# A change to a kernel

A Trainium2 kernel in raw Bass for eight cores. Each change is traced through the code before it is run; then its result is given, and at the end why.

## The inputs

From the reference program:

~~~python
kernel_name = 'mk_recurrent_d1_jaxref_1024_19e06c'
def setup_inputs(seed: int = 0):
    np.random.seed(seed)
    _w = jnp.asarray
    def _L0_attn_setup():
        import jax, jax.numpy as jnp
        import numpy as np
        EMBED_DIM = 1024
        NUM_HEADS = 16
        CONTEXT = 250
        MAX_PERIOD = 10000.0
        HEAD_DIM = EMBED_DIM // NUM_HEADS
        def _apply_rope(q, k):
            B, H, T, D = q.shape
            ds = jnp.arange(D // 2, dtype=jnp.float32)
            freqs = jnp.exp(ds * (-np.log(MAX_PERIOD) * 2.0 / D))
            ts = jnp.arange(T, dtype=jnp.float32)
            ang = ts[:, None] * freqs[None, :]
            cos = jnp.cos(ang)
            sin = jnp.sin(ang)
            def rot(x):
                xr = x.reshape(B, H, T, D // 2, 2)
                xa, xb = (xr[..., 0], xr[..., 1])
                ya = xa * cos - xb * sin
                yb = xa * sin + xb * cos
                return jnp.stack([ya, yb], axis=-1).reshape(B, H, T, D)
            return (rot(q), rot(k))
        key = jax.random.key(seed)
        k1, k2, k3 = jax.random.split(key, 3)
        B, T = (2, 2048)
        query = jax.random.normal(k1, (B, T, EMBED_DIM), jnp.float32)
        in_proj_w = jax.random.normal(k2, (3 * EMBED_DIM, EMBED_DIM), jnp.float32) * EMBED_DIM ** (-0.5)
        out_proj_w = jax.random.normal(k3, (EMBED_DIM, EMBED_DIM), jnp.float32) * EMBED_DIM ** (-0.5)
        return {'query': query, 'in_proj_w': in_proj_w, 'out_proj_w': out_proj_w}
    _L0_attn_in = _L0_attn_setup()
    def _L0_ffn_setup():
        import jax, jax.numpy as jnp
        import numpy as np
        import math
        D_IN = 1024
        FEATURES = (4096, 4096, 1024)
        BATCH, SEQ = (8, 2048)
        def _conn_dense(kernel_bool, x):
            w = jnp.where(kernel_bool, jnp.float32(1.0), jnp.float32(-1.0))
            return x @ w
        key = jax.random.key(seed)
        kx, kk0, kk1, kk2 = jax.random.split(key, 4)
        x = jax.random.normal(kx, (BATCH, SEQ, D_IN), dtype=jnp.float32)
        k0 = jax.random.randint(kk0, (2 * D_IN, FEATURES[0]), 0, 2).astype(jnp.bool_)
        k1 = jax.random.randint(kk1, (FEATURES[0], FEATURES[1]), 0, 2).astype(jnp.bool_)
        k2 = jax.random.randint(kk2, (FEATURES[1], FEATURES[2]), 0, 2).astype(jnp.bool_)
        s0 = jnp.asarray(1.0 / math.sqrt(2 * D_IN), dtype=jnp.float32)
        s1 = jnp.asarray(1.0 / math.sqrt(FEATURES[0]), dtype=jnp.float32)
        s2 = jnp.asarray(1.0 / math.sqrt(FEATURES[1]), dtype=jnp.float32)
        return {'x': x, 'k0': k0, 'k1': k1, 'k2': k2, 's0': s0, 's1': s1, 's2': s2}
    _L0_ffn_in = _L0_ffn_setup()
    _d = {
        "L0_attn_query": _L0_attn_in["query"],
        "L0_attn_in_proj_w": _L0_attn_in["in_proj_w"],
        "L0_attn_out_proj_w": _L0_attn_in["out_proj_w"],
        "L0_ffn_k0": _L0_ffn_in["k0"],
        "L0_ffn_k1": _L0_ffn_in["k1"],
        "L0_ffn_k2": _L0_ffn_in["k2"],
        "L0_ffn_s0": _L0_ffn_in["s0"],
        "L0_ffn_s1": _L0_ffn_in["s1"],
        "L0_ffn_s2": _L0_ffn_in["s2"],
    }
    _x0 = _d["L0_attn_query"]
    _d["L0_attn_query"] = jax.random.normal(jax.random.fold_in(jax.random.key(seed), 1), (8, 2048, 1024), dtype=_x0.dtype)
    del _x0
    return _d
~~~

## The kernel

This version passes the check below. Parts that the changes do not touch are left out, as marked.

~~~python
import numpy as np
import ml_dtypes
import concourse.bass as bass
import concourse.mybir as mybir
from concourse.bass_utils import run_bass_kernel_spmd
F32 = mybir.dt.float32
F16 = mybir.dt.float16
BF16 = mybir.dt.bfloat16
F8 = mybir.dt.float8e4
U8 = mybir.dt.uint8
U16 = mybir.dt.uint16
U32 = mybir.dt.uint32
# ... lines 13 to 16 left out
NB = 4
NEG_BIG = -1.0e30
H2_SCALE = 2.0 ** -10
F1_ORDER = [1, 6, 2, 7, 5, 4, 3]
F2_ORDER = [1, 2, 5, 6, 7, 4, 3]
QUAD = dict(a11=0, a21=1, a12=2, a22=3, s2=4, s3=5, s4=6)
LEFT = {1: "a11", 2: "a12", 3: "s4", 4: "a22", 5: "a21", 6: "s2", 7: "s3"}
# ... lines 24 to 34 stand in the diff
def out_tile(b, n):
    if b == 0:
        return n % 4, n // 4
    return [(0, 0), (1, 0), (2, 1), (3, 1), (2, 0), (3, 0), (0, 1), (1, 1)][n]
def build_nc():
    nc = bass.Bass("TRN2", target_bir_lowering=False, dynamic_dma_scratch_size=4096)
# ... lines 41 to 52 left out
    dw0 = nc.dram_tensor("w0s", [8, 128, 4096], U8, kind="Internal")
# ... lines 54 to 58 left out
    def at(name, shape, dtype, base, off):
        return nc.alloc_sbuf_tensor_at(name, shape, dtype, offset=nc.lookup_mloc(base).addr + off)
# ... lines 61 to 67 left out
    vv = [sbuf(f"v{i}", [128, 1024], BF16) for i in range(6)]
# ... lines 69 to 96 left out
    ps = [nc.alloc_psum_tensor(f"ps{i}", [128, 512], F32) for i in range(8)]
# ... lines 98 to 107 left out
    s_stage = [sem(f"dma_stage{i}") for i in range(4)]
    s_pst = [sem(f"dma_P_store{i}") for i in range(4)]
    s_dst = [sem(f"dma_D_store{i}") for i in range(4)]
# ... lines 111 to 125 left out
    p_qk = sem("pe_qk")
    p_v = sem("pe_v")
# ... lines 128 to 130 left out
    p_op = sem("pe_outproj")
# ... lines 132 to 138 left out
    a_cast = sem("act_cast")
    a_v = sem("act_v")
# ... lines 141 to 158 left out
    v_xn = sem("dve_ln_norm")
    v_d0 = sem("dve_D")
    v_conv = sem("dve_conv")
    v_x3 = sem("dve_X3")
# ... lines 163 to 171 left out
    v_rope = sem("dve_rope")
# ... lines 173 to 185 left out
    def f1_done(b, g, m):
        return 7 * wg(b, g) + F1_ORDER.index(m) + 1
    def f2_done(b, c, m):
        return 7 * wg2(b, 0) + 2 * F2_ORDER.index(m) + c + 1
# ... lines 190 to 218 left out
    def ring_tile(key):
        return ringF[ring[key][0]]
# ... lines 221 to 230 left out
    def wp_tile(kind, j):
        return j % 2 if kind == "qk" else 2 + j % 2
    def wp_row(kind, j):
        return {"qk": j, "v": 8 + j, "wo": 12 + j}[kind]
    q_count, p_stores, p_seen = {}, [0] * 4, {}
    q_loads = [0] * 4
    for b in range(NB):
# ... lines 238 to 248 stand in the diff
            if b:
                q_loads[t] += 1
                q_count[(b, "wo", j)] = q_loads[t]
# ... lines 252 to 258 stand in the diff
        return first[1] if g == 0 else ringP[2]
    def y_tile(g):
        return first[2] if g == 0 else ringP[3]
    def quad(h, name):
        return h[:, QUAD[name] * 4096:(QUAD[name] + 1) * 4096]
    def first_col(b, i):
# ... lines 265 to 269 left out
    def pt_done(b, s):
        c, h = divmod(s, 2)
        return s_pt[c % 2][h], 16 * (4 * b + c // 2 + 1)
    def ring_key_free(key):
        kind = key[0]
        if kind == "a":
            g = key[1]
            return [(p_f0, 4 * g + 4), (s_dst[g % 4], 16 * (g // 4 + 1))]
        if kind == "b":
            return [(v_d0, key[1] + 1)]
# ... lines 280 to 296 left out
    with nc.Block() as block:
        @block.sync
        def _(e):
            held = {}
            def load(key, src):
                slot, _n = ring[key]
                for s, val in held.get(slot, []):
# ... lines 304 to 306 left out
            def load_seq(n):
                key = ring_seq[n]
                if key[0] == "d":
                    if key[1] == 1:
                        e.wait_ge(s_dst[key[2] % 4], 16 * 2)
                    load(key, dw0.ap()[key[2]])
                elif key[0] == "f1":
                    _k, b, g, m = key
                    if m in RAW:
                        load(key, dk1.ap()[g, RAW[m]])
                    else:
                        load(key, dw1.ap()[g, TSUM[m]])
                else:
                    _k, b, m, i = key
                    if m in RAW:
                        load(key, dk2.ap()[RAW[m], i])
                    else:
                        load(key, dw2.ap()[TSUM[m], i])
            def load_r(g, qi):
                load(("r", g, qi), dk1.ap()[g, qi])
            def prob_transpose(b, s):
                c, h = divmod(s, 2)
# ... lines 329 to 333 left out
            def xn_transpose(t):
                e.wait_ge(v_xn, t + 1)
# ... lines 336 to 338 left out
            def load_q(b, kind, j):
                t = WO_TILE[j] if kind == "wo" else wp_tile(kind, j)
                if kind == "qk":
                    if j >= 2:
                        e.wait_ge(p_qk, 16 * b + 2 * (j - 2) + 2)
                    else:
                        e.wait_ge(p_op, 8 * b - (0 if j else 4 if b == 1 else 2))
                elif kind == "v":
                    if j >= 2:
                        e.wait_ge(p_v, 8 * b + 4)
                    else:
                        e.wait_ge(p_op, 8 * b - (0 if j else 4 if b == 1 else 2))
                elif t == 0:
                    e.wait_ge(p_qk, 16 * b + 14)
                elif t == 1:
                    e.wait_ge(p_qk, 16 * b + 16)
                else:
                    e.wait_ge(p_v, 8 * b + 8)
                if b == 1 or b == 2 and kind != "wo":
                    e.wait_ge(s_pst[t], 16 * p_seen[(b, kind, j)])
                if b == 2:
                    e.wait_ge(s_pst[t], 16 * p_stores[t])
                e.dma_start(ringP[t][:].bitcast(BF16), dwb.ap()[wp_row(kind, j)]).then_inc(s_Q[t], 16)
# ... lines 362 to 378 left out
            for g in range(2):
                for qi in (3, 1, 0, 2):
                    load_r(g, qi)
            k2_seq = list(K2_SLOT)
            k2_at = {43: [0], 47: [1], 48: [2], 49: [3], 50: [4], 54: [5], 55: [6], 56: [7]}
# ... lines 384 to 396 stand in the diff
                    g, pos = divmod(t, 7)
                    if b:
                        if t:
                            load_seq(base + 15 + t)
                    elif g < 8:
# ... lines 402 to 414 left out
                    if b == 0:
                        for i in k2_at.get(t, []):
                            load(("k2",) + k2_seq[i], dk2.ap()[k2_seq[i][0], k2_seq[i][1]])
                if b + 1 < NB:
                    load_tables(b + 1)
# ... lines 420 to 431 stand in the diff
                        e.wait_ge(s_t3[i], 16 * 4)
                        e.wait_ge(s_t4[i], 16 * 4)
                    e.wait_ge(s_w2, 16 * 6)
                    e.wait_ge(s_w2a, 16 * 2)
                else:
                    for pos in range(7):
                        if b + 1 < NB and pos == 5:
                            load_q(b + 1, "qk", 0)
                            load_q(b + 1, "v", 0)
                        if b + 1 < NB and pos == 6:
                            load_q(b + 1, "v", 1)
                            load_q(b + 1, "qk", 1)
                        for n in (base + 72 + 2 * pos, base + 73 + 2 * pos):
                            if n < len(ring_seq):
                                load_seq(n)
            for n in range(8):
                tt, fh = out_tile(NB - 1, n)
                e.wait_ge(v_out, 8 * (NB - 1) + n + 1)
                rows = slice((NB - 1) * 512 + tt * 128, (NB - 1) * 512 + (tt + 1) * 128)
# ... lines 451 to 453 left out
                e.wait_ge(s_fin[i], 16 * 2)
        @block.gpsimd
        def _(e):
            for i in range(2):
                e.memset(Pb[i][:], 0.0).then_inc(g_set, 1)
# ... lines 459 to 473 stand in the diff
                t = wp_tile(kind, j)
                e.wait_ge(a_cast, cast_no(b, n))
                e.dma_start(dwb.ap()[wp_row(kind, j)], ringP[t][:].bitcast(BF16)).then_inc(s_pst[t], 16)
            def store_t(g, which):
                if which == 0:
                    e.wait_ge(v_t1, g + 1)
                    e.dma_start(dw1.ap()[g, 0], ring_tile(("r", g, 1))[:]).then_inc(s_t1[g % 2], 16)
# ... lines 481 to 486 left out
                else:
                    e.wait_ge(a_t4, 2 * g + 2)
                    e.dma_start(dw1.ap()[g, 3], ring_tile(("r", g, 2))[:]).then_inc(s_t4[g % 2], 16)
            def load_x(t):
                if t > 4:
                    e.wait_ge(v_xn, t)
                e.dma_start(xb[:], dx.ap()[t * 128:(t + 1) * 128, :]).then_inc(s_x, 16)
            def load_wo(j):
                t = WO_TILE[j]
# ... lines 496 to 506 left out
                e.dma_start(ringP[t][:].bitcast(BF16), dwp.ap()[wp_row("wo", j)]).then_inc(s_P[t], 16)
            def store_w2(w, i):
                if w == 0:
                    e.wait_ge(v_w2, i + 1)
                    e.dma_start(dw2.ap()[0, i], ring_tile(("k2", 1, i))[:]).then_inc(s_w2a, 16)
# ... lines 512 to 518 left out
            def load_ob(b, n):
                tt, fh = out_tile(b, n)
# ... lines 521 to 529 left out
                rows = slice(b * 512 + tt * 128, b * 512 + (tt + 1) * 128)
                e.dma_start(ob[n % 4][:], dx.ap()[rows, fh * 512:fh * 512 + 512]).then_inc(s_ob[n % 4], 16)
            def store_out(b, n):
                tt, fh = out_tile(b, n)
                e.wait_ge(v_out, 8 * b + n + 1)
                rows = slice(b * 512 + tt * 128, b * 512 + (tt + 1) * 128)
                e.dma_start(dout.ap()[rows, fh * 512:fh * 512 + 512], ob[n % 4][:]).then_inc(s_out[n % 4], 16)
            e.dma_start(sc, dsc.ap()).then_inc(s_const, 16)
# ... lines 538 to 553 stand in the diff
            for g in range(8):
                if g == 0:
                    store_t(0, 0)
                if g == 7:
                    load_wo(0)
                store_t(g, 3)
# ... lines 560 to 562 left out
                    store_t(g + 1, 1)
                if g in (0, 2, 4):
                    load_x(5 + g // 2)
            for n in range(4):
                load_ob(0, n)
            for j in (1, 2, 3):
# ... lines 569 to 576 stand in the diff
                    if n < 2:
                        store_w2(0, n)
                        store_w2(2, n)
                    if n % 2:
                        store_w2(1, n // 2)
                        store_w2(3, n // 2)
                    j = n
                    t = WO_TILE[j]
                    e.wait_ge(s_P[t], 16)
# ... lines 586 to 596 stand in the diff
                        load_x(4 * (b + 1) + j)
                for n in range(4):
                    load_ob(b, n)
                for n in range(8):
                    if b + 1 < NB:
                        store_out(b, n)
# ... lines 603 to 605 left out
        def _(e):
# ... lines 607 to 610 left out
            def warm(count):
                for _i in range(count):
                    e.matmul(ps[5][:], Pb[0][:, 0:128], Pb[0][:, 0:512], start=True, stop=True)
            def ln_transposes(t):
                bk = 7 - t % 2
                e.wait_ge(v_xn, t + 1)
# ... lines 617 to 619 left out
                for c in range(8):
                    ins = e.transpose(ps[bk][:].bitcast(F16)[:, c * 128:(c + 1) * 128],
# ... lines 622 to 624 left out
            def f0_unit(b, g, u):
                k = 4 * g + u
                bk = k % 3
                wait_bank(bk)
                if b == 0:
                    key = ("a", g)
                    e.wait_ge(v_d0, g + 1)
                else:
                    key = ("d", b, g)
                    ring_wait(e, key)
                w = ring_tile(key)[:].bitcast(F8)
                for kc in range(8):
                    col = (u * 8 + kc) * 128
                    ins = e.matmul(ps[bk][:], w[:, col:col + 128], xn[:, kc * 512:kc * 512 + 512],
                                   start=kc == 0, stop=kc == 7)
                ins.then_inc(p_f0, 1)
                bank_free[bk] = (a_f0, 32 * b + k + 1)
            def wait_p(b, kind, j):
# ... lines 643 to 649 stand in the diff
                    e.wait_ge(s_Q[t], 16 * q_count[(b, kind, j)])
            def qk_unit(b, g, isk):
                bk = 3 + isk
                wait_bank(bk)
                wait_p(b, "qk", g)
                w = ringP[wp_tile("qk", g)][:].bitcast(BF16)
                for kc in range(8):
                    col = (isk * 8 + kc) * 128
                    ins = e.matmul(ps[bk][:], w[:, col:col + 128], xn[:, kc * 512:kc * 512 + 512],
                                   start=kc == 0, stop=kc == 7)
                ins.then_inc(p_qk, 1)
                bank_free[bk] = (v_rope, 16 * b + 2 * g + isk + 1)
            def v_unit(b, g):
                half, tt = divmod(g, 4)
                bk = 5 + g % 2
                wait_bank(bk)
                wait_p(b, "v", 2 * half)
                wait_p(b, "v", 2 * half + 1)
                for kc in range(8):
                    w = ringP[wp_tile("v", 2 * half + kc // 4)][:].bitcast(BF16)
                    ins = e.matmul(ps[bk][:], xn[:, kc * 512 + tt * 128:kc * 512 + tt * 128 + 128],
                                   w[:, kc % 4 * 512:kc % 4 * 512 + 512], start=kc == 0, stop=kc == 7)
                ins.then_inc(p_v, 1)
# ... lines 673 to 678 stand in the diff
                    f = first_col(b, i)
                    for hh in range(2):
                        bk = 3 + 2 * j + hh
                        wait_bank(bk)
                        o = hh * 64
                        ins = e.matmul(ps[bk][:, f:384],
                                       qT[o:o + 64, c * 512 + i * 128:c * 512 + i * 128 + 128],
                                       kT[o:o + 64, c * 768 + i * 128 + f:c * 768 + i * 128 + 384],
                                       start=True, stop=True)
# ... lines 688 to 693 stand in the diff
                for i in range(4):
                    f = first_col(b, i)
                    for o in range(f, 384, 128):
                        kt = 4 * b + i - 2 + o // 128
                        for hh in range(2):
                            h = 2 * c + hh
                            blk = (i * 2 + hh) * 384 + o
                            ins = e.matmul(ps[7][hh * 64:hh * 64 + 64, i * 128:(i + 1) * 128],
                                           vv[kt % 6][:, h * 64:h * 64 + 64],
# ... lines 703 to 705 left out
            def product(b, g, m):
                w_no = wg(b, g)
                if b == 0:
# ... lines 709 to 712 left out
                    w = {1: first[3] if g == 0 else ring_tile(("r", g, 0)), 2: y_tile(g), 3: ring_tile(("r", g, 3)),
                         4: ring_tile(("r", g, 2)), 5: ring_tile(("r", g, 1)), 6: x2_tile(g), 7: x3_tile(g)}[m]
                else:
# ... lines 716 to 720 left out
                    w = ring_tile(key)
# ... lines 722 to 740 left out
                for fc in range(2):
                    for kc in range(16):
                        col = (fc * 16 + kc) * 128
                        ins = e.matmul(ps[bk][:, fc * 256:fc * 256 + 256], w[:, col:col + 128],
# ... lines 745 to 754 left out
            def product2(b, c, m):
# ... lines 756 to 778 left out
                for kc in range(16):
# ... lines 780 to 785 left out
                    w = ring_tile(key)[:].bitcast(F8)
                    ins = e.matmul(ps[bk][:], a[:, kc * 256 + c * 128:kc * 256 + c * 128 + 128],
# ... lines 788 to 796 left out
            def plain2(n):
                tt, fh = out_tile(0, n)
                th, c = divmod(tt, 2)
                bk = n % 4
                wait_bank(bk)
                for kh in range(2):
# ... lines 803 to 809 left out
                    for kc in range(16):
                        ins = e.matmul(ps[bk][:], a[:, kc * 256 + c * 128:kc * 256 + c * 128 + 128],
# ... lines 812 to 815 left out
            def outproj(b, n):
                tt, fh = out_tile(b, n)
# ... lines 818 to 820 left out
                for j in (2 * fh, 2 * fh + 1):
                    wait_p(b, "wo", j)
                wait_bank(bk)
                for c in range(8):
                    w = ringP[WO_TILE[2 * fh + c // 4]][:].bitcast(BF16)
                    ins = e.matmul(ps[bk][:], qT[:, c * 512 + tt * 128:c * 512 + tt * 128 + 128],
                                   w[:, c % 4 * 512:c % 4 * 512 + 512], start=c == 0, stop=c == 7)
                ins.then_inc(p_op, 1)
# ... lines 829 to 833 left out
                ln_transposes(t)
                if t < 3:
                    warm(6)
            for b in range(NB):
                if b == 0:
# ... lines 839 to 860 stand in the diff
                    product(b, g, F1_ORDER[pos])
                if b == 0:
                    for n in range(8):
                        for k in OP_BEFORE0.get(n, []):
                            outproj(0, k)
                        plain2(n)
                    outproj(0, 7)
                else:
                    for k in range(14):
                        for n in OP_BEFORE.get(k, []):
# ... lines 871 to 873 left out
        def _(e):
# ... lines 875 to 880 left out
            def ln_evict(t):
                e.wait_ge(p_xT, t + 1)
                dst = xn[:].rearrange("p (c n) -> p c n", c=8)[:, :, t * 128:(t + 1) * 128]
                src = ps[7 - t % 2][:].bitcast(F16).rearrange("p (c n) -> p c n", c=8)
                e.copy(dst, src).then_inc(a_xT, 1)
# ... lines 886 to 896 stand in the diff
            def f0_evict(b, g, u):
                k = 4 * g + u
                kh, fc = divmod(u, 2)
                e.wait_ge(p_f0, 32 * b + k + 1)
                if b == 1 and k == 0:
                    e.wait_ge(s_w2, 16 * 6)
                dst = h1[:, 0:16384].rearrange("p (kh th kc n) -> p kh th kc n", kh=2, th=2, kc=16)[:, kh, :, 2 * g + fc]
                e.activation(dst, ps[k % 3][:].rearrange("p (th n) -> p th n", th=2), AF.Relu,
                             scale=sg[:, 0:1]).then_inc(a_f0, 1)
# ... lines 906 to 918 left out
            def av_evict(b, c):
                e.wait_ge(p_av, 8 * b + c + 1)
                e.copy(qT[:, c * 512:(c + 1) * 512], ps[7][:]).then_inc(a_av, 1)
            def h2_part(name, g):
                return quad(h2, name)[:, g * 512:(g + 1) * 512]
            def f1_evict(b, g, m):
                w_no = wg(b, g)
                par = w_no % 2
                if m == 1:
# ... lines 928 to 930 left out
                    e.copy(s1[par][:], ps[0][:]).then_inc(a_s1, 1)
                elif m == 2:
                    e.wait_ge(p_w, f1_done(b, g, 2))
                    e.activation(h2_part("a11", g), ps[0][:], AF.Relu, scale=sg[:, 1:2]).then_inc(a_c11, 1)
# ... lines 935 to 943 left out
            def t_cast(g, which, half):
                cols = slice(half * 2048, half * 2048 + 2048)
                if which == 2:
                    t, s, bias, scale = x2_tile(g), a_t2, 3.0, -2.0
                else:
                    t, s, bias, scale = ring_tile(("r", g, 2)), a_t4, -4.0, 2.0
                e.wait_ge(v_x4, g + 1)
                e.activation(t[:, cols].bitcast(F8), t[:, cols], AF.Copy, bias=bias, scale=scale,
                             saturate=False).then_inc(s, 1)
# ... lines 953 to 957 left out
                e.activation(gb[n % 2][:], src, AF.Silu, scale=fin[:]).then_inc(s, 1)
            e.wait_ge(g_set, 3)
            for t in range(4):
                ln_inv(t)
                if t:
# ... lines 963 to 988 stand in the diff
                    g, pos = divmod(t, 7)
                    s, r = divmod(t, 3)
                    if s < 16 and r < 2:
                        exps(b, s, r)
                    if t % 6 == 3 and t >= 9:
# ... lines 994 to 997 left out
                    if b == 0 and g < 8:
                        if pos < 2:
                            t_cast(g, 4, pos)
                        elif g + 1 < 8:
                            if pos in (4, 5):
                                t_cast(g + 1, 2, pos - 4)
                if b == 0:
                    for n in range(8):
                        e.wait_ge(p_pl, n + 1)
                        silu(0, n, ps[n % 4][:])
                        if n < 4:
                            i, w = divmod(n, 2)
# ... lines 1010 to 1013 left out
                else:
                    for k in range(14):
                        m, c = F2_ORDER[k // 2], k % 2
                        w_no = wg2(b, c)
                        if m == 1:
                            e.wait_ge(p_w, f2_done(b, c, 1))
                            e.wait_ge(a_r21, w_no - 1)
                            e.copy(s1[c][:], ps[3 * c][:]).then_inc(a_s1, 1)
                        elif m == 2:
                            e.wait_ge(p_w, f2_done(b, c, 2))
                            silu(b, c, ps[3 * c][:])
# ... lines 1025 to 1034 left out
        def _(e):
# ... lines 1036 to 1051 left out
            def ln_norm(t, buf):
# ... lines 1053 to 1064 left out
                e.tensor_scalar(dst[:], buf[:], lnst[:, o + 12:o + 13], lnst[:, o + 15:o + 16],
                                op0=ALU.subtract, op1=ALU.mult).then_inc(v_xn, 1)
            def diff(dst, plus2, minus, done):
                mark(e.tensor_tensor(dst.bitcast(U16), plus2.bitcast(U16), minus.bitcast(U16), op=ALU.subtract))
                settle()
                e.tensor_scalar(dst.bitcast(U32), dst.bitcast(U32), 6, None,
                                op0=ALU.logical_shift_left).then_inc(done, 1)
# ... lines 1072 to 1074 left out
            def conv0(g):
                ring_wait(e, ("a", g))
                ring_wait(e, ("b", g))
                a = ring_tile(("a", g))[:]
                b2 = ring_tile(("b", g))[:]
                or2(b2)
                diff(a, b2, a, v_d0)
            def signs(dst, src, done):
                e.tensor_scalar(dst, src, 7, 0xB8B8B8B8, op0=ALU.logical_shift_left,
                                op1=ALU.bitwise_xor).then_inc(done, 1)
            def conv(key):
# ... lines 1086 to 1088 left out
                w = ring_tile(key)[:].bitcast(U32)
                signs(w, w, v_conv)
            def wsum(g, q):
                r = [ring_tile(("r", g, qi))[:] for qi in range(4)]
                x3, x2, y = x3_tile(g)[:], x2_tile(g)[:], y_tile(g)[:]
                if q == 1:
                    ring_wait(e, ("r", g, 3))
                    ring_wait(e, ("r", g, 1))
                    if g == 0:
                        e.wait_ge(a_cast, 9)
                    elif g <= 2:
                        e.wait_ge(p_qk, 16)
                        e.wait_ge(s_pst[g % 2], 16)
                    if g >= 3:
                        e.wait_ge(p_w, f1_done(0, g - 2, 7))
                        e.wait_ge(s_t3[g % 2], 16 * (g // 2))
                    or2(r[1])
                    e.tensor_tensor(x3.bitcast(U16), r[1].bitcast(U16), r[3].bitcast(U16),
                                    op=ALU.subtract).then_inc(v_x3, 1)
                elif q == 2:
                    ring_wait(e, ("r", g, 0))
                    if g == 0:
                        e.wait_ge(a_cast, 10)
                    if g == 1:
                        e.wait_ge(p_v, 8)
                        e.wait_ge(s_pst[2], 16)
                    if g >= 2:
                        e.wait_ge(p_w, f1_done(0, g - 1, 6))
                        e.wait_ge(s_t2, 16 * g)
                    e.wait_ge(v_x3, g + 1)
                    e.tensor_tensor(x2.bitcast(U16), x3.bitcast(U16), r[0].bitcast(U16),
                                    op=ALU.subtract).then_inc(v_x2, 1)
                    e.wait_ge(v_x2, g + 1)
                    e.tensor_scalar(x3.bitcast(U32), x3.bitcast(U32), 6, None,
                                    op0=ALU.logical_shift_left).then_inc(v_t3, 1)
                elif q == 3:
                    ring_wait(e, ("r", g, 2))
                    if g == 0:
                        e.wait_ge(a_cast, 11)
                    if g == 1:
                        e.wait_ge(s_pst[3], 16)
                    if g >= 2:
                        e.wait_ge(p_w, f1_done(0, g - 1, 2))
                    signs(y.bitcast(U32), r[2].bitcast(U32), v_y)
                    e.wait_ge(v_y, g + 1)
                    e.tensor_tensor(r[2].bitcast(U16), r[2].bitcast(U16), x2.bitcast(U16),
                                    op=ALU.add).then_inc(v_x4, 1)
                elif q == 4:
                    diff(r[1], r[1], r[0], v_t1)
                elif q == 5:
                    if g == 0:
                        e.wait_ge(a_cast, 12)
# ... lines 1141 to 1146 left out
            def rope(b, g, isk):
                n = 16 * b + 2 * g + isk
                dst = kT[:, g * 768 + 256:g * 768 + 768] if isk else qT[:, g * 512:(g + 1) * 512]
                bank = ps[3 + isk]
                sw, tr = swp[n % 2], rtr[n % 2]
                e.wait_ge(p_qk, n + 1)
                if n >= 2:
                    e.wait_ge(v_rope, n - 1)
                mark(e.stream_shuffle(sw[:], bank[:], swmask))
                mark(e.tensor_mul(tr[:], bank[:], cosb[:]))
                e.wait_ge(v_own, own - 1)
                mark(e.tensor_mul(sw[:], sw[:], sinb[:]))
                settle()
                e.tensor_add(dst, tr[:], sw[:]).then_inc(v_rope, 1)
            def h1_sums(b, g):
                cols = slice(g * 512, (g + 1) * 512)
                a11, a21, a12, a22, t2, t3, t4 = [quad(h1, n)[:, cols]
                                                  for n in ("a11", "a21", "a12", "a22", "s2", "s3", "s4")]
                e.wait_ge(a_f0, 32 * b + 4 * g + 4)
                if b == 1 and g == 0:
                    e.wait_ge(s_w2, 16 * 6)
                mark(e.tensor_sub(t3, a11, a21))
                settle()
                mark(e.tensor_add(a21, a21, a22))
                settle()
                mark(e.tensor_sub(t2, a21, a11))
                settle()
                e.tensor_sub(t4, t2, a12).then_inc(v_h1, 1)
# ... lines 1175 to 1200 left out
            def combine(b, w_no, m, bk, done):
                par = w_no % 2
                e.wait_ge(p_w, done)
                if m == 6:
# ... lines 1205 to 1207 left out
                    e.tensor_add(s2[par][:], s1[par][:], ps[bk + 1][:]).then_inc(d_s2, 1)
                elif m == 7:
                    if w_no >= 2:
                        e.wait_ge(a_r22, w_no - 1)
                    e.tensor_add(s3[par][:], s1[par][:], ps[bk + 1][:]).then_inc(d_s3, 1)
                elif m == 5:
                    e.wait_ge(d_s3, w_no + 1)
                    e.tensor_sub(s3[par][:], s3[par][:], ps[bk + 2][:]).then_inc(d_c22, 1)
                elif m == 4:
                    e.tensor_add(s1[par][:], s1[par][:], ps[bk + 1][:]).then_inc(d_c21, 1)
                elif m == 3:
                    e.tensor_sub(s2[par][:], s2[par][:], ps[bk + 2][:]).then_inc(d_c12, 1)
            def rowmax(b, s, j):
# ... lines 1221 to 1225 left out
                for hh in range(2):
                    e.wait_ge(p_sc, 2 * n + hh + 1)
                    col = 2 * (n % 4) + hh
                    e.tensor_tensor_reduce(Tb[n % 2][:, hh * 384 + f:hh * 384 + 384], ps[3 + 2 * j + hh][:, f:384],
# ... lines 1230 to 1244 left out
            def finish(b, n):
# ... lines 1246 to 1248 left out
                e.wait_ge(p_op, gn + 1)
                e.tensor_mul(gb[n % 2][:], gb[n % 2][:], ps[6 + n % 2][:]).then_inc(v_mul, 1)
# ... lines 1251 to 1253 left out
            def w2_conv(j):
                qi, area, m = [(0, "a11", 1), (2, "a12", 2), (1, "s2", 6), (3, "s3", 7)][j]
                e.wait_ge(p_w, f1_done(0, 7, m))
                for i in range(2):
                    ring_wait(e, ("k2", qi, i))
                    ins = e.tensor_scalar(quad(h1, area)[:, i * 2048:(i + 1) * 2048].bitcast(U32),
                                          ring_tile(("k2", qi, i))[:].bitcast(U32), 7, 0xB8B8B8B8,
                                          op0=ALU.logical_shift_left, op1=ALU.bitwise_xor)
                ins.then_inc(v_w2c, 1)
            def w2_sums(i):
                r = [ring_tile(("k2", qi, i))[:] for qi in range(4)]
# ... lines 1265 to 1286 left out
            settle()
            mark(e.tensor_scalar(fin[:], sc[:, 2:3], sab[:, 1:2], sab[:, 0:1], op0=ALU.mult, op1=ALU.mult))
            settle()
            mark(e.tensor_scalar_mul(fin[:], fin[:], 4.0 / H2_SCALE))
            settle()
            e.tensor_scalar_mul(sg[:, 1:2], sg[:, 1:2], H2_SCALE).then_inc(v_scal, 1)
# ... lines 1293 to 1313 stand in the diff
                    for i in range(4):
                        e.wait_ge(s_out[i], 16 * 2 * b)
                for t in range(56):
                    g, pos = divmod(t, 7)
                    if t:
                        pg, pm = (t - 1) // 7, F1_ORDER[(t - 1) % 7]
                        if pm in (6, 7, 5, 4, 3):
                            combine(b, wg(b, pg), pm, 0, f1_done(b, pg, pm))
                    s, r = divmod(t, 3)
# ... lines 1323 to 1327 left out
                    if b == 0:
                        if t < 2:
                            wsum(0, 4 + 2 * t)
                        if g + 1 < 8 and pos:
                            wsum(g + 1, pos)
# ... lines 1333 to 1385 left out
def _prep(L0_attn_query, L0_attn_in_proj_w, L0_attn_out_proj_w,
# ... lines 1387 to 1392 left out
    wo = wout.reshape(2, 512, 2, 4, 128).transpose(0, 2, 4, 3, 1).reshape(4, 128, 2048)
    wp = np.ascontiguousarray(np.concatenate([wqk, wv, wo]))
# ... lines 1395 to 1429 left out
~~~

## The check

Each version is built for the chip and then run in the instruction-level simulator with its race detector on. The run must end, and the outputs must be finite and agree with the reference within bounds. A version can fail by a data race, a semaphore race, a deadlock, NaN or inf, wrong values, a read of memory that it has not written, or a refusal by the build. The simulator fills memory that was never written with NaN and refuses most reads of bytes that still belong to an earlier tile. The race detector takes semaphore waits and drains, with what follows from them, as order. Queue order serves between TensorE's matmuls and transposes, except in the row-tile case below; on another engine it does not order a compute instruction's write after an earlier compute instruction's read, whatever the distance. It also counts as data races, when nothing orders them, two engines on one PSUM bank and 32-partition quadrant, reads included; two matmuls from different row tiles of one tiling mode into one bank and quadrant; and two Pool instructions in which different Q7 cores both read or both write the same 16 partitions, the cores being counted from each operand's start partition. A wait on an engine's compute instruction covers its earlier compute instructions. Most reads of SBUF or PSUM bytes last written under another tensor's name are refused, padding included.

## Change 1, to the kernel above

~~~diff
--- before.py
+++ after.py
@@ -24,11 +24,13 @@
 BANK = {1: 0, 2: 0, 6: 1, 7: 1, 4: 1, 5: 2, 3: 2}
 RAW = {1: 0, 2: 2, 3: 3}
 TSUM = {5: 0, 6: 1, 7: 2, 4: 3}
-GROUP_ORDER = ["f f q f k f v".split()] * 7 + ["q k f f v f f".split()]
+FIRST_F = 8
+ROUND = "f q f k f v".split()
 LN_SLOT = [4, 17, 30, 43]
 WP_ORDER = [("qk", 0), ("v", 0), ("v", 1), ("qk", 1), ("qk", 2), ("qk", 3), ("qk", 4), ("v", 2), ("v", 3),
             ("qk", 5), ("qk", 6), ("qk", 7)]
-WP_CASTS = {0: 4, 1: 5, 2: 6, 3: 7, 4: 10, 5: 11, 6: 12, 7: 12}
+WP_CASTS = {-1: 3, 0: 4, 1: 5, 2: 6, 3: 7, 4: 10, 5: 11, 6: 12, 7: 12}
+KEPT0 = 8
 WO_TILE = [0, 2, 3, 1]
 OP_BEFORE = {2: [0], 3: [1], 7: [2], 8: [3], 10: [4], 11: [5], 12: [6], 13: [7]}
 OP_BEFORE0 = {2: [0, 1], 3: [2], 4: [3], 5: [4], 6: [5], 7: [6]}
@@ -238,11 +240,11 @@
         for n, (kind, j) in enumerate(WP_ORDER):
             t = wp_tile(kind, j)
             p_seen[(b, kind, j)] = p_stores[t]
-            if b >= 2 or b == 1 and n < 4:
+            if b >= 2 or b == 1 and n >= KEPT0:
                 q_loads[t] += 1
                 q_count[(b, kind, j)] = q_loads[t]
             else:
-                p_stores[t] += b == 1 or n < 4
+                p_stores[t] += b == 1 or n >= KEPT0
         for j in range(4):
             t = WO_TILE[j]
             p_seen[(b, "wo", j)] = p_stores[t]
@@ -252,7 +254,13 @@
             else:
                 p_stores[t] += 1
     def cast_no(b, n):
-        return n + 1 if b == 0 else 12 + n - 3
+        return 12 * b + n + 1
+    def phase_a():
+        f = 0
+        for r in range(-1, 8):
+            for kind in ROUND if r >= 0 else ["f"] * FIRST_F:
+                yield kind, r, f if kind == "f" else r
+                f += kind == "f"
     def x3_tile(g):
         return first[0] if g == 0 else ringP[g % 2]
     def x2_tile(g):
@@ -384,13 +392,17 @@
             for b in range(NB):
                 base = 78 * (b - 1)
                 if b:
-                    for g in range(8):
-                        load_seq(base + 8 + g)
-                        if b >= 2 and g < 6:
-                            load_q(b, "qk", g + 2)
-                            if g == 3:
+                    load_seq(base + 8)
+                    load_seq(base + 9)
+                    for r in range(8):
+                        if r in (1, 2, 3, 5, 6, 7):
+                            load_seq(base + 8 + [0, 2, 3, 4, 0, 5, 6, 7][r])
+                        if r == 3:
+                            if b >= 2:
                                 load_q(b, "v", 2)
-                                load_q(b, "v", 3)
+                            load_q(b, "v", 3)
+                        if b >= 2 and r < 6 or 3 <= r < 6:
+                            load_q(b, "qk", r + 2)
                     for j in range(4):
                         load_q(b, "wo", j)
                 for t in range(57):
@@ -420,12 +432,8 @@
                 if b == 0:
                     for n in range(4):
                         load_seq(n)
-                    load_q(1, "qk", 0)
-                    load_q(1, "v", 0)
                     for n in range(4, 8):
                         load_seq(n)
-                    load_q(1, "v", 1)
-                    load_q(1, "qk", 1)
                     e.wait_ge(s_t2, 16 * 8)
                     for i in range(2):
                         e.wait_ge(s_t1[i], 16 * 4)
@@ -459,15 +467,12 @@
             e.memset(eps[:], 1e-5).then_inc(g_set, 1)
             def load_stage(b, n):
                 kind, j = WP_ORDER[n]
-                if b == 0:
-                    if n >= 4:
-                        e.wait_ge(a_cast, n - 3)
-                    elif n >= 2:
-                        e.wait_ge(v_xn, 2 * (n - 1))
-                elif n >= 8:
-                    e.wait_ge(a_cast, cast_no(1, n - 4))
-                else:
+                if n >= 4:
+                    e.wait_ge(a_cast, cast_no(b, n - 4))
+                elif b:
                     e.wait_ge(p_pl, 8 if n % 2 else 6)
+                elif n >= 2:
+                    e.wait_ge(v_xn, 2 * (n - 1))
                 e.dma_start(stage[n % 4][:], dwp.ap()[wp_row(kind, j)]).then_inc(s_stage[n % 4], 16)
             def store_p(b, n):
                 kind, j = WP_ORDER[n]
@@ -538,16 +543,18 @@
             e.wait_ge(s_x0[3], 16)
             for n in range(4):
                 load_stage(0, n)
-            loaded, stored = 4, 0
-            for g in range(8):
-                e.wait_ge(v_d0, g + 1)
-                e.dma_start(dw0.ap()[g], ring_tile(("a", g))[:]).then_inc(s_dst[g % 4], 16)
-                while stored < min(4, WP_CASTS[g]):
+            loaded, stored, kept = 4, KEPT0, 0
+            for r in range(-1, 8):
+                while kept < min(8, [2, 3, 4, 5, 6, 7, 8, 8, 8][r + 1]):
+                    e.wait_ge(v_d0, kept + 1)
+                    e.dma_start(dw0.ap()[kept], ring_tile(("a", kept))[:]).then_inc(s_dst[kept % 4], 16)
+                    kept += 1
+                while loaded < min(12, WP_CASTS[r] + 4):
+                    load_stage(0, loaded)
+                    loaded += 1
+                while stored < WP_CASTS[r]:
                     store_p(0, stored)
                     stored += 1
-                while loaded < min(12, WP_CASTS[g] + 4):
-                    load_stage(0, loaded)
-                    loaded += 1
             load_x(4)
             store_t(0, 2)
             store_t(0, 1)
@@ -569,8 +576,8 @@
                 load_wo(j)
             for n in range(8):
                 if n == 6:
-                    load_stage(1, 4)
-                    load_stage(1, 6)
+                    load_stage(1, 0)
+                    load_stage(1, 2)
                 store_out(0, n)
                 if n < 4:
                     load_ob(0, n + 4)
@@ -586,11 +593,11 @@
                     e.dma_start(dwb.ap()[wp_row("wo", j)], ringP[t][:].bitcast(BF16)).then_inc(s_pst[t], 16)
             for b in range(1, NB):
                 if b == 1:
-                    load_stage(1, 5)
-                    load_stage(1, 7)
-                    for n in range(4, 12):
+                    load_stage(1, 1)
+                    load_stage(1, 3)
+                    for n in range(KEPT0):
                         store_p(1, n)
-                        if n < 8:
+                        if n + 4 < KEPT0:
                             load_stage(1, n + 4)
                 if b + 1 < NB:
                     for j in range(4):
@@ -643,7 +650,7 @@
                 n = WP_ORDER.index((kind, j)) if kind != "wo" else 0
                 if kind == "wo" and b == 0:
                     e.wait_ge(s_P[WO_TILE[j]], 16)
-                elif kind != "wo" and (b == 0 or b == 1 and n >= 4):
+                elif kind != "wo" and (b == 0 or b == 1 and n < KEPT0):
                     e.wait_ge(a_cast, cast_no(b, n))
                 else:
                     t = WO_TILE[j] if kind == "wo" else wp_tile(kind, j)
@@ -673,6 +680,7 @@
                 bank_free[bk] = (a_v, 8 * b + g + 1)
             def scores(b, s):
                 c = s // 2
+                e.wait_ge(v_rope, 16 * b + 2 * c + 2)
                 for j in range(2):
                     i = 2 * (s % 2) + j
                     n = 32 * b + 2 * s + j
@@ -688,6 +696,8 @@
                         ins.then_inc(p_sc, 1)
                         bank_free[bk] = (v_ttr, 2 * n + hh + 1)
             def attend(b, c):
+                if c == 0:
+                    e.wait_ge(a_v, 8 * b + 8)
                 for h in range(2):
                     e.wait_ge(*pt_done(b, 2 * c + h))
                 wait_bank(7)
@@ -839,22 +849,16 @@
                     e.wait_ge(a_xT, 4)
                 else:
                     e.wait_ge(s_xT, 16 * 4 * b)
-                for g in range(8):
-                    u = 0
-                    for kind in GROUP_ORDER[g]:
-                        if kind == "f":
-                            f0_unit(b, g, u)
-                            u += 1
-                        elif kind == "v":
-                            v_unit(b, g)
-                        else:
-                            qk_unit(b, g, int(kind == "k"))
+                for kind, _r, j in phase_a():
+                    if kind == "f":
+                        f0_unit(b, j // 4, j % 4)
+                    elif kind == "v":
+                        v_unit(b, j)
+                    else:
+                        qk_unit(b, j, int(kind == "k"))
                 for t in range(56):
                     g, pos = divmod(t, 7)
                     if t % 3 == 0 and t // 3 < 16:
-                        if t == 0:
-                            e.wait_ge(v_rope, 16 * b + 16)
-                            e.wait_ge(a_v, 8 * b + 8)
                         scores(b, t // 3)
                     if t % 6 == 3 and t >= 9:
                         attend(b, (t - 9) // 6)
@@ -886,11 +890,14 @@
             def cast(b, n):
                 kind, j = WP_ORDER[n]
                 t = wp_tile(kind, j)
-                e.wait_ge(s_stage[n % 4], 16 * (n // 4 + 1 + 2 * b))
-                if kind == "qk" and j >= 2:
-                    e.wait_ge(p_qk, 16 * b + 2 * (j - 2) + 2)
-                elif kind == "v" and j >= 2:
-                    e.wait_ge(p_v, 8 * b + 4)
+                e.wait_ge(s_stage[n % 4], 16 * (n // 4 + 1 + 3 * b))
+                if j >= 2:
+                    if kind == "qk":
+                        e.wait_ge(p_qk, 16 * b + 2 * (j - 2) + 2)
+                    else:
+                        e.wait_ge(p_v, 8 * b + 4)
+                elif b:
+                    e.wait_ge(p_op, 8 if j else 4)
                 if p_seen[(b, kind, j)]:
                     e.wait_ge(s_pst[t], 16 * p_seen[(b, kind, j)])
                 e.copy(ringP[t][:].bitcast(BF16), stage[n % 4][:]).then_inc(a_cast, 1)
@@ -963,26 +970,22 @@
                     ln_evict(t - 1)
             ln_evict(3)
             e.wait_ge(v_scal, 1)
-            cast(0, 0)
             for b in range(NB):
-                done = 1 if b == 0 else 4
-                for g in range(8):
-                    u = 0
-                    for kind in GROUP_ORDER[g]:
-                        if kind == "f":
-                            f0_evict(b, g, u)
-                            u += 1
-                        if kind == "v":
-                            e.wait_ge(p_v, 8 * b + g + 1)
-                            half, tt = divmod(g, 4)
-                            e.copy(vv[(4 * b + tt) % 6][:, half * 512:half * 512 + 512],
-                                   ps[5 + g % 2][:]).then_inc(a_v, 1)
-                        if b < 2 and done < WP_CASTS[g] and (u == 2 or kind == "k"):
-                            cast(b, done)
-                            done += 1
-                    if b == 0 and g == 7:
-                        t_cast(0, 2, 0)
-                        t_cast(0, 2, 1)
+                done = 0
+                for kind, r, j in phase_a():
+                    if kind == "f":
+                        f0_evict(b, j // 4, j % 4)
+                    if kind == "v":
+                        e.wait_ge(p_v, 8 * b + j + 1)
+                        half, tt = divmod(j, 4)
+                        e.copy(vv[(4 * b + tt) % 6][:, half * 512:half * 512 + 512],
+                               ps[5 + j % 2][:]).then_inc(a_v, 1)
+                    if done < min(WP_CASTS[r], 12 if b == 0 else KEPT0 if b == 1 else 0) and (r >= 0 or j >= 4):
+                        cast(b, done)
+                        done += 1
+                if b == 0:
+                    t_cast(0, 2, 0)
+                    t_cast(0, 2, 1)
                 for t in range(57):
                     if t:
                         f1_evict(b, (t - 1) // 7, F1_ORDER[(t - 1) % 7])
@@ -1293,21 +1296,22 @@
             conv0(0)
             for b in range(NB):
                 e.wait_ge(s_tab, 32 * (b + 1))
-                for g in range(8):
-                    if b == 0 and g + 1 < 8:
-                        conv0(g + 1)
-                    if g:
-                        h1_sums(b, g - 1)
-                    rope(b, g, 0)
-                    rope(b, g, 1)
-                    if b == 0 and g == 6:
-                        wsum(0, 1)
-                    if b == 0 and g == 7:
-                        for q in (2, 5, 3):
+                if b == 0:
+                    conv0(1)
+                    conv0(2)
+                for r in range(8):
+                    if b == 0 and r in (0, 1, 2, 4, 5):
+                        conv0({0: 3, 1: 4, 2: 5, 4: 6, 5: 7}[r])
+                    for g in {0: (0, 1), 2: (2,), 3: (3,), 4: (4,), 6: (5,), 7: (6,)}.get(r, ()):
+                        h1_sums(b, g)
+                    rope(b, r, 0)
+                    rope(b, r, 1)
+                    if b == 0 and r >= 5:
+                        for q in {5: (1,), 6: (2, 5), 7: (3,)}[r]:
                             wsum(0, q)
-                h1_sums(b, 7)
                 if b:
                     conv(("f1", b, 0, 1))
+                h1_sums(b, 7)
                 if b == 0:
                     e.wait_ge(s_mask, 16)
                 else:
~~~

### Trace

1. The hunks in order.
- Constants: `GROUP_ORDER` gives way to `FIRST_F`, `ROUND`, `WP_CASTS[-1]`, `KEPT0 = 8`.
- Accounting: `q_loads` and `p_stores` split at n >= 8 in b = 0 and b = 1.
- `cast_no` becomes `12*b+n+1`, and `phase_a()` is new.
- Sync: ring loads spread over rounds; `load_q(1, ...)` only for v3, qk5, qk6, qk7; four early loads removed.
- Pool: `load_stage` waits, the block 0 loop of `dw0` stores, stage loads and `store_p`; block 1 stages n = 0..7.
- PE: `wait_p` split, waits moved into `scores` and `attend`, phase order.
- ACT: `cast` waits and count `3*b`, phase order.
- DVE: order of `conv0`, `h1_sums`, `rope`, `wsum(0, q)`.

2. `phase_a` yields f 0..7 at r = -1, then each round gives three f, one q, k and v. 8 + 24 = 32 f units, so j//4 ends at 7 and the `p_f0` total is kept. Round r holds f 8+3r to 10+3r.

3. Can DVE and PE block one another in block 0? conv0(0..2) run first, and conv0(3) before h1_sums(0,0) and (0,1), which need f 7. PE needs f 16 (g = 4) at the end of round 2; conv0(4) runs at DVE r = 1. f 20 in round 4 needs conv0(5), from r = 2. f 24 in round 5 needs conv0(6), from r = 4. f 28 in round 6 needs conv0(7), from r = 5. h1_sums(4) at r = 4 needs f 19, in round 3; h1_sums(5) at r = 6 needs f 23, in round 5; h1_sums(6) at r = 7 needs f 27, in round 6. Every producer precedes its consumer.

4. Casts in block 0: n = 0, 1, 2 come after f 4, 5, 6; n = 3 at r = 0, 4 at r = 1, 5 at r = 2, 6 at r = 3, then 7, 8, 9 at r = 4, 10 at r = 5, 11 at r = 6. Cast 7 (v2) waits `p_v` 4, and v units 0..3 lie in rounds 0..3. Cast 9 (qk5) waits `p_qk` 8, from round 3. Cast 11 (qk7) waits `p_qk` 12, from round 5, and `s_pst[1]` 16. Stage loads 4..6 wait `a_cast` 1..3, load 7 waits 4; these follow the casts. No cycle here.

5. Pool stores in block 0: `stored` starts at 8. At r = 4 `store_p(0, 8)` (v3, tile 3) and `store_p(0, 9)` (qk5, tile 1) go out, at r = 5 `store_p(0, 10)` (qk6, tile 0), at r = 6 `store_p(0, 11)` (qk7, tile 1). So from casts `s_pst` gets: tile 0 once, tile 1 twice, tile 2 never, tile 3 once. The old code stored n = 0..3 (qk0, v0, v1, qk1), which was one store for each of tiles 0, 2, 3, 1. Who relies on these counts?

6. Cast 11 relies on one: `p_seen[(0,"qk",7)]` is 1, and the wait on `s_pst[1]` 16 is met by the store of qk5. It also means the second store is issued only after the first has landed, so the increments on that semaphore do not mix.

7. `wsum`, which no hunk touches, relies on fixed counts:
`elif g <= 2: e.wait_ge(p_qk, 16); e.wait_ge(s_pst[g % 2], 16)`.
`wsum(1, 1)` runs at t = 1 of block 0 (g = 0, pos = 1). `x3_tile(1)` is `ringP[1]`, and it is written by `e.tensor_tensor(x3..., r[1], r[3], op=ALU.subtract)`. The wait at 16 is satisfied by qk5's store. qk7's store reads `ringP[1]` and completes at 32.

8. Is that DMA read ordered before the DVE write by another path? `p_qk` 16 proves that PE has read qk7 after `a_cast` 12; it says nothing of the store. ACT waits `s_pst[1]` only at 16. Pool's later `store_t` DMAs carry their own semaphores, and the printed Pool lines between do not wait on `s_pst[1]` at 32. `ring_wait` for ("r", 1, 3) and ("r", 1, 1) covers loads on sync, whose printed frees name `s_dst`, `p_f0` and `v_d0`; some frees are left out. Even a later DMA landing would not prove the earlier one: the Trainium skill's DMA page says that completion is known only by the DMA's own semaphore reaching its full count. So DVE overwrites `ringP[1]` with nothing ordering it after the read by `store_p(0, 11)`. That is a data race on SBUF, present on every schedule as far as the printed waits go.

9. The other fixed counts: `wsum(1, 2)` at t = 2 waits `e.wait_ge(s_pst[2], 16)`. Tile 2 has no cast store in block 0 now. The only increment left in block 0 is the wo store for j = 1 (`WO_TILE[1]` = 2), in Pool's `for n in range(8)` after the g loop. Pool reaches it only after `store_t(1, 3)`, which waits `a_t4` 4. That comes from `t_cast(1, 4, ...)`, which waits `v_x4` 2, which `wsum(1, 3)` increments, behind `wsum(1, 2)` on the same DVE queue. This is a cycle, hence a hang as well, one step later than the race.

10. `wsum(2, 1)` waits `s_pst[0]` 16 for `ringP[0]`: one store (qk6), closed. `wsum(1, 3)` waits `s_pst[3]` 16 for `ringP[3]`: one store (v3), closed.

11. Block 1, briefly: stage loads are 3 per slot in block 0, so the count `n//4 + 1 + 3*b` agrees. `wait_p` uses `a_cast` 13..20 for n < 8. `load_q` covers v3, qk5, qk6, qk7, matching `q_count`. `scores` now waits `v_rope` 16b+2c+2 for its own c, the pair that rope(b, c) completes; `attend` waits `a_v` 8b+8 at c = 0.

12. Two faults stem from the changed set of stored tiles. The race is met first in program order: the write of `ringP[1]` at t = 1 against the DMA read of qk7's store. The hang on `s_pst[2]` follows at t = 2 and is certain if the run gets that far. With the race detector on, the forecast is a data race, with deadlock as the close alternative should the detector report only at the end.

Verdict before the run: it fails with a data race (chance of passing: 3 in 100).

### Result

The version failed with a data race.

~~~text
RaceCondition: Single-core race (core 0)
WRITE(ringP1) without proper synchronization with prior op READ(ringP1) that updates dma_P_store1 to 32, but this WRITE only waited on dma_P_store1 >= 16. The prior op is SDMA packets on SWDGE queue 0 (qPoolDynamic) engines 0,1,2,3,4,5,6,7,8,9,10,11,12,13,14,15 (#24 on engine 0).
Prior Instruction I-1112 :  PL DMACopy out=[dt.bfloat16@wps_set+1835008:[[2048, 128], [1, 2048]]] in=[dt.bfloat16@ringP1_set:[[2048, 128], [1, 2048]]] queue=qPoolDynamic mode=Copy oob_is_err=True cce_op=AluOpType.bypass single_packet=False ant_dge_precooked=False  update:S[dma_P_store1]+=16
Current Instruction I-16156 : DVE TensorTensor out=[dt.uint16@ringP1_set:[[2048, 128], [1, 2048]]] in=[dt.uint16@ringF5_set:[[2048, 128], [1, 2048]], dt.uint16@ringF7_set:[[2048, 128], [1, 2048]]] op=AluOpType.subtract  update:S[dve_X3]++1
~~~

## Trying a fix

Steps 5, 7 and 8 found it: I-16156 is the subtract of `wsum(1, 1)` into `ringP1`, waiting only on `dma_P_store1` 16, while I-1112, qk7's store, brings 32. The repair must wait for both stores and drop step 9's impossible `s_pst[2]` wait; the stores themselves are intended.

~~~diff
--- before.py
+++ after.py
@@ -1102,5 +1102,5 @@
                     elif g <= 2:
                         e.wait_ge(p_qk, 16)
-                        e.wait_ge(s_pst[g % 2], 16)
+                        e.wait_ge(s_pst[g % 2], 16 * p_seen[(0, "wo", WO_TILE.index(g % 2))])
                     if g >= 3:
                         e.wait_ge(p_w, f1_done(0, g - 2, 7))
@@ -1115,5 +1115,4 @@
                     if g == 1:
                         e.wait_ge(p_v, 8)
-                        e.wait_ge(s_pst[2], 16)
                     if g >= 2:
                         e.wait_ge(p_w, f1_done(0, g - 1, 6))
~~~

`p_seen` gives two block 0 stores for tile 1 and one for tile 0, so the waits become 32 and 16. Both tile 1 stores are issued before Pool's `store_t` loop, so 32 is reachable. Tile 2 has no cast store to protect, and `p_v` 8 covers its matmul reads. Tile 3 keeps its right count of 16. The risk is a hidden fault in left-out ring frees or in `load_wo`, or in block 1's new order; the printed counts there agree. Chance of passing: 70 in 100.

The patched version passed the check.

The pass agrees with both hunks: the wait on `s_pst[1]` becomes 32, and the wait on `s_pst[2]` is gone, though neither hunk was run alone and the patched version was not run on a chip. It cures the fault. The overlap of the subtract with qk7's store is given up, and that overlap was the race. `wsum(1, 3)` keeps a literal `e.wait_ge(s_pst[3], 16)`, right for one store but better derived from `p_seen` too.

## Why change 1 failed

The rule that decides: a write into a buffer that a DMA reads must be ordered after that read. A wait for the DMA's own full count gives the order. A wait for a later DMA that wrote through the same rings would order the read too. By the race report the subtract had no such order after qk7's store. Before the change, qk1's was the only store from tile 1 ahead of that write, so 16 was the full count. A chip is exposed too: `dwb` could keep overwritten qk7 weights, which `load_q(1, "qk", 7)` reads (not run).

The trace in hindsight. The forecast was right. Step 8 decided it, on the counts of steps 5 to 7, which hold when recounted. One sentence of step 8 is false for this hazard: within one ring a later packet's write comes after an earlier packet's read, so a later DMA that has landed through the same rings does prove the earlier read over. The verdict stands, as the report shows that no such order reached the subtract. Step 1's "only" passes over the unchanged `load_q(b, "wo", j)` calls, which still run in block 1; nothing in the forecast depends on it.

The second fault of steps 9 and 12 holds by the code. No run showed it, as the race was reported first, and the patched version lacks it, for the wait on `s_pst[2]` is gone there.

The result settles step 8's reservation about left-out lines for `ringP[1]`: no order existed.

To carry over. When a change alters which buffers are stored, recount the increments per tile and check every fixed wait on those semaphores, unchanged lines included: a count too low races with the last store unless something else orders that store's read first, and one that is never produced in time hangs.
